# A change to a kernel

A Trainium2 kernel in Tile. Each change is traced through the code before it is run; then its result is given, and at the end why.

## The inputs

From the reference program:

~~~python
kernel_name = 'mk_adj_resnorm_d2_adj_64_36567a'
def setup_inputs(seed: int = 0):
    np.random.seed(seed)
    _w = jnp.asarray
    def _rec_inputs():
        import jax
        import jax.numpy as jnp
        _gk = jax.random.key(seed)
        x = -0.0002928 + 1 * jax.random.normal(jax.random.fold_in(_gk, 1), (8, 2048, 64), jnp.float32)
        _w = (1.0 + jnp.arange(2048, dtype=jnp.float32)) ** -0.5
        _w = _w / _w.mean()
        _pij = jnp.clip(0.00390625 * _w[:, None] * _w[None, :], 0.0, 1.0)
        _a = jax.random.uniform(jax.random.fold_in(_gk, 2), (2048, 2048)) < _pij
        _a = jnp.logical_or(_a, jnp.swapaxes(_a, -1, -2))
        _a = jnp.logical_or(_a, jnp.eye(2048, dtype=bool))
        _af = _a.astype(jnp.float32)
        _af = _af / jnp.maximum(_af.sum(-1, keepdims=True), 1.0)
        adj = _af
        return x, adj
    x, adj = _rec_inputs()
    def _L0_gnn_setup():
        import jax, jax.numpy as jnp
        import numpy as np
        key = jax.random.key(seed)
        ks = jax.random.split(key, 5)
        B, N, IN, OUT, K, D = (32, 2048, 64, 64, 3, 16)
        x = jax.random.normal(ks[0], (B, N, IN), dtype=jnp.float32)
        A = jax.random.uniform(ks[1], (N, N), dtype=jnp.float32)
        A = A / jnp.sum(A, axis=-1, keepdims=True)
        embedding = jax.random.normal(ks[2], (N, D), dtype=jnp.float32) * 0.3
        weight = jax.random.normal(ks[3], (D, K, IN, OUT), dtype=jnp.float32) * 0.1
        bias = jax.random.normal(ks[4], (D, OUT), dtype=jnp.float32) * 0.1
        return {'x': x, 'A': A, 'embedding': embedding, 'weight': weight, 'bias': bias}
    _L0_gnn_all = _L0_gnn_setup()
    _L0_gnn_in = {k: v for k, v in _L0_gnn_all.items() if k in ('embedding', 'weight', 'bias', )}
    del _L0_gnn_all
    def _L1_gnn_setup():
        import jax, jax.numpy as jnp
        import numpy as np
        CHEB_K = 3
        EMBED_DIM = 16
        DIM_IN = 64
        DIM_OUT = 64
        key = jax.random.key(seed)
        k1, k2, k3, k4, k5 = jax.random.split(key, 5)
        B, N, C, D = (32, 2048, DIM_IN, EMBED_DIM)
        x = jax.random.normal(k1, (B, N, C), dtype=jnp.float32)
        node_embeddings = jax.random.normal(k2, (N, D), dtype=jnp.float32)
        lap = jax.random.normal(k3, (N, N), dtype=jnp.float32) / jnp.sqrt(jnp.float32(N))
        weights_pool = jax.random.normal(k4, (D, CHEB_K + 1, C, DIM_OUT), dtype=jnp.float32) * 0.05
        bias_pool = jax.random.normal(k5, (D, DIM_OUT), dtype=jnp.float32) * 0.05
        return {'x': x, 'node_embeddings': node_embeddings, 'lap': lap, 'weights_pool': weights_pool, 'bias_pool': bias_pool}
    _L1_gnn_all = _L1_gnn_setup()
    _L1_gnn_in = {k: v for k, v in _L1_gnn_all.items() if k in ('node_embeddings', 'weights_pool', 'bias_pool', )}
    del _L1_gnn_all
    return {
        "x": x,
        "adj": adj,
        "L0_gnn_embedding": _L0_gnn_in["embedding"],
        "L0_gnn_weight": _L0_gnn_in["weight"],
        "L0_gnn_bias": _L0_gnn_in["bias"],
        "L1_gnn_node_embeddings": _L1_gnn_in["node_embeddings"],
        "L1_gnn_weights_pool": _L1_gnn_in["weights_pool"],
        "L1_gnn_bias_pool": _L1_gnn_in["bias_pool"],
    }
~~~

## The kernel

This version passes the check below.

~~~python
from contextlib import ExitStack
import concourse.bass as bass
import concourse.tile as tile
from concourse import mybir
from concourse.masks import make_identity
from concourse._compat import with_exitstack
F32 = mybir.dt.float32
F32R = mybir.dt.float32r
AF = mybir.ActivationFunctionType
ALU = mybir.AluOpType
AX = mybir.AxisListType
P = 128
N = 2048
B = 8
C = 64
D = 16
NJ = N // P
BC = B * C
NB = 256
NBLK = N // NB
SB = NB // P
BQ = BC // P
GROUPS = NB * B // P
LN_EPS = 1e-5
V0 = C // 2
V1 = C // 4
class Pinned:
    def __init__(self, tc, engine):
        self._tc, self._engine = tc, engine
    def __getattr__(self, name):
        f = getattr(self._engine, name)
        def call(*args, **kwargs):
            return self._tc.keep_in_program_order(f(*args, **kwargs))
        return call
@with_exitstack
def two_graph_layers(ctx: ExitStack, tc: tile.TileContext, x, x_t, adj_b, layers, out):
    nc = tc.nc
    PSUM = bass.MemoryType.PSUM
    pe, dve, act, pool = (Pinned(tc, e) for e in (nc.tensor, nc.vector, nc.scalar, nc.gpsimd))
    sp = Pinned(tc, nc.sync)
    const = ctx.enter_context(tc.tile_pool(name="const", bufs=1))
    feat = ctx.enter_context(tc.tile_pool(name="feat", bufs=1))
    stream = ctx.enter_context(tc.tile_pool(name="stream", bufs=4))
    wgt = ctx.enter_context(tc.tile_pool(name="wgt", bufs=1))
    two = ctx.enter_context(tc.tile_pool(name="two", bufs=2))
    one = ctx.enter_context(tc.tile_pool(name="one", bufs=1))
    four = ctx.enter_context(tc.tile_pool(name="four", bufs=4))
    small = ctx.enter_context(tc.tile_pool(name="small", bufs=2))
    dram = ctx.enter_context(tc.tile_pool(name="dram", bufs=1, space=bass.MemoryType.DRAM))
    ps_acc = ctx.enter_context(tc.tile_pool(name="ps_acc", bufs=2, space=PSUM))
    ps_big = ctx.enter_context(tc.tile_pool(name="ps_big", bufs=2, space=PSUM))
    def heads(t):
        return t.rearrange("p (b c) -> p b c", b=B)
    def big(name):
        return ps_big.tile([P, 2, 512], F32, tag="big", name=name)
    def copy(i, dst, src, scale=None):
        if i % 2:
            act.activation(dst, src, AF.Copy, scale=scale or 1.0)
        elif scale:
            dve.tensor_scalar(dst, src, scale, None, op0=ALU.mult)
        else:
            dve.tensor_copy(dst, src)
    X = [None] * NJ
    U = [None] * NJ
    def new_x(j):
        X[j] = feat.tile([P, BC], F32, tag=f"x{j}", name=f"x{j}")
        return X[j]
    for j in range(NJ):
        act.dma_start(out=new_x(j), in_=x[j * P:(j + 1) * P, :])
    def halves(a, h, lo):
        dve.tensor_copy(h, a)
        dve.tensor_tensor(lo, a, h.bitcast(F32), op=ALU.subtract)
        return h.bitcast(F32), lo.bitcast(F32)
    raw = []
    for li, (emb_t, _, _, bias) in enumerate(layers):
        e = two.tile([P, NB], F32, tag="acc", name="eraw")
        pool.dma_start(out=e, in_=emb_t.rearrange("d (c n) -> (d c) n", c=NBLK))
        b = four.tile([D, C], F32, tag="f2k", name="braw")
        pool.dma_start(out=b, in_=bias)
        raw.append((e, b))
    ident = const.tile([P, P], F32, tag="ident", name="ident")
    make_identity(nc, ident)
    eps = const.tile([P, 1], F32, tag="eps", name="eps")
    nc.vector.memset(eps, LN_EPS)
    mask = const.tile([P, 4], F32, tag="mask", name="mask")
    e01 = [const.tile([P, 2, NB], F32R, tag=f"e01{i}", name=f"e01{i}") for i in range(2)]
    es = [const.tile([P, NB], F32R, tag=f"es{i}", name=f"es{i}") for i in range(2)]
    bst = [const.tile([P, C], F32R, tag=f"bst{i}", name=f"bst{i}") for i in range(2)]
    s1 = const.tile([P, N], F32R, tag="s1", name="s1")
    for t in (*e01, *bst, *es, s1):
        nc.gpsimd.memset(t.bitcast(F32), 0.0)
    cst = const.tile([P, NJ], F32, tag="cst", name="cst")
    inv = const.tile([P, NJ], F32, tag="inv", name="inv")
    estk = []
    for li, (e, b) in enumerate(raw):
        hl = one.tile([P, 2, NB], F32R, tag="sq", name="hl")
        eh = halves(e, hl[:, 0, :], hl[:, 1, :])
        hb = four.tile([D, 2, C], F32R, tag="f2k", name="hb")
        bh = halves(b, hb[:, 0, :], hb[:, 1, :])
        ed = dram.tile([4 * D, N], F32, tag=f"ed{li}", name=f"ed{li}")
        for q in range(4):
            pool.dma_start(out=ed[q * D:(q + 1) * D, :].rearrange("d (c n) -> (d c) n", c=NBLK), in_=eh[q % 2])
            pool.dma_start(out=bst[li][q * D:(q + 1) * D, :].bitcast(F32), in_=bh[q // 2])
        if li == 1:
            for q in range(4):
                pool.dma_start(out=s1[q * D:(q + 1) * D, :].bitcast(F32),
                               in_=ed[(q // 2) * D:(q // 2 + 1) * D, :])
        estk.append(ed)
    dve.tensor_reduce(mask, ident.rearrange("p (q n b) -> p n q b", q=4, n=4), AX.XY, ALU.add)
    wd = {k: [dram.tile([P, 8, P], F32, tag=f"wd{k}{c}", name=f"wd{k[0]}{k[1]}{c}") for c in range(v // 8)]
          for k, v in {(0, 0): V0, (0, 1): V1, (1, 0): V0, (1, 1): V0}.items()}
    raw_weights = {}
    def load_weights(li, kk, c):
        part = slice(8 * c, 8 * c + 8)
        a = one.tile([P, 8, P], F32, tag="wraw", name="wraw")
        act.dma_start(out=a, in_=layers[li][1][kk][:, part, :])
        third = None
        if kk == 0:
            third = one.tile([P, 8, C], F32, tag="wthird", name="wthird")
            act.dma_start(out=third, in_=layers[li][2][:, part, :])
        raw_weights[li, kk, c] = a, third
    def split_weights(li, kk, c):
        a, third = raw_weights.pop((li, kk, c))
        if kk == 0:
            dve.tensor_tensor(a[:, :, 0:C], a[:, :, 0:C], third, op=ALU.subtract)
        s = one.tile([P, 8, P], F32R, tag="wsplit", name="wsplit")
        dve.tensor_copy(s, a)
        for r in (32, 96):
            dve.tensor_tensor(s[r:r + 32, :, :], a[r:r + 32, :, :], s[r:r + 32, :, :].bitcast(F32),
                              op=ALU.subtract)
        pool.dma_start(out=wd[li, kk][c], in_=s.bitcast(F32))
    bxd = {(li, j): dram.tile([NB * B, C], F32, tag=f"bx{li}{j}", name=f"bx{li}{j}")
           for li in range(2) for j in range(NBLK)}
    pd = {(li, j): dram.tile([P, GROUPS * C], F32, tag=f"pd{li}{j}", name=f"pd{li}{j}")
          for li in range(2) for j in range(NBLK)}
    x1d = [dram.tile([NB * B, C], F32, tag=f"x1d{j}", name=f"x1d{j}") for j in range(NBLK)]
    cd = [dram.tile([2, SB, P], F32, tag=f"cd{j}", name=f"cd{j}") for j in range(NBLK)]
    def rows_of(t):
        return t.rearrange("(s p) o -> p s o", p=P)
    class Stage:
        def __init__(self, n, li, kk, j):
            self.n, self.li, self.kk, self.j = n, li, kk, j
            self.half = (li, kk) == (0, 1)
            self.units = C // 2 if self.half else C
            self.e01 = e01[n % 2]
            self.t = None
        def load_e(self):
            queue = pool if self.n == 0 else sp
            cols = slice(self.j * NB, (self.j + 1) * NB)
            for h in range(2):
                queue.dma_start(out=self.e01[64 * h:64 * h + 64, h, :].bitcast(F32), in_=estk[self.li][:, cols])
            if self.half:
                sp.dma_start(out=es[self.j % 2][0:4 * D, :].bitcast(F32), in_=estk[1][:, cols])
            if (self.li, self.kk) == (1, 1):
                self.c = two.tile([P, 2, NB], F32, tag="c", name="c")
                sp.dma_start(out=self.c, in_=cd[self.j].rearrange("k s p -> k (s p)").partition_broadcast(P))
        def load_acc(self):
            self.acc = two.tile([P, GROUPS, C], F32, tag="acc", name="acc")
            if self.kk == 0:
                pool.dma_start(out=self.acc, in_=rows_of(bxd[self.li, self.j]))
            else:
                sp.dma_start(out=self.acc, in_=pd[self.li, self.j].rearrange("p (s o) -> p s o", o=C))
        def features(self):
            if self.t is None:
                self.t = two.tile([P, NB, B], F32, tag="t", name="t")
            return self.t
        def load_xt(self):
            t = self.features()
            sp.dma_start(out=t[0:C, :, :], in_=x_t[:, self.j * NB:(self.j + 1) * NB, :])
        def bias(self):
            ps = big("pb")
            for s in range(SB):
                pe.matmul(ps[:, s, 0:C], self.e01[:, 0, s * P:(s + 1) * P], bst[self.li], start=True, stop=True)
            for s in range(SB):
                j = SB * self.j + s
                bx = four.tile([P, BC], F32, tag="f2k", name="bx")
                dve.tensor_tensor(heads(bx), heads(X[j]), ps[:, s, None, 0:C].to_broadcast([P, B, C]), op=ALU.add)
                rows = bxd[self.li, self.j].rearrange("(n b) o -> n b o", b=B)[s * P:(s + 1) * P]
                pool.dma_start(out=rows, in_=heads(bx))
        def weights(self, g):
            if g % 4 == 0:
                self.ws = two.tile([P, 8, P], F32R, tag="wst", name="wst")
                sp.dma_start(out=self.ws.bitcast(F32), in_=wd[self.li, self.kk][g // 4])
            if g == 0:
                room = wgt.tile([P, NB * C], F32, tag="w", name="w")
                self.room = room[:, NB * self.units:]
                self.w = room[:, 0:NB * self.units].rearrange("p (n o) -> p n o", n=NB)
            ps = big("pw")
            psv = ps.rearrange("p a (u n) -> p (a u) n", n=NB)
            for i in range(4):
                pe.matmul(psv[:, i, :], self.ws[:, 2 * (g % 4) + i // 2, :], self.e01[:, i % 2, :],
                          start=True, stop=True)
            copy(g if not self.half else 1, self.w[:, :, 4 * g:4 * g + 4], psv.rearrange("p u n -> p n u"))
        def apply(self, c):
            ps = big("po")
            s0 = 4 * c
            t = self.t.rearrange("p n b -> p (n b)")
            for s in range(4):
                for q in range(4):
                    n0 = (s0 + s) * 16 + 4 * q
                    rows, nodes = slice(n0 * B, n0 * B + 32), slice(n0, n0 + 4)
                    if self.half:
                        for h in range(2):
                            r = slice(64 * h, 64 * h + 64)
                            pe.matmul(ps[32 * q:32 * q + 32, h, s * P:(s + 1) * P], t[r, rows],
                                      self.w[r, nodes, :].rearrange("p n o -> p (n o)"), start=True, stop=True)
                    else:
                        psv = ps.rearrange("p a (s x) -> p (a s) x", s=2)
                        pe.matmul(psv[32 * q:32 * q + 32, s, :], t[:, rows],
                                  self.w[:, nodes, :].rearrange("p n o -> p (n o)"), start=True, stop=True)
            acc = self.acc[:, s0:s0 + 4, :]
            for i in range(4):
                if self.half:
                    for h in range(2):
                        dst = acc[:, :, 32 * h:32 * h + 32]
                        src = ps[:, h, :].rearrange("p (s n o) -> p s n o", s=4, n=4)[:, :, i, :]
                        dve.scalar_tensor_tensor(dst, src, mask[:, i:i + 1], dst, op0=ALU.mult, op1=ALU.add)
                else:
                    src = ps.rearrange("p a (s n o) -> p (a s) n o", s=2, n=4)[:, :, i, :]
                    dve.scalar_tensor_tensor(acc, src, mask[:, i:i + 1], acc, op0=ALU.mult, op1=ALU.add)
        def post(self, part, s0=0, s1=GROUPS):
            a = self.acc[:, s0:s1, :]
            flat = a.rearrange("p s o -> p (s o)")
            g = s1 - s0
            if self.kk == 0:
                if part == 0:
                    pool.dma_start(out=pd[self.li, self.j], in_=flat)
                return
            if part == 0:
                mean = small.tile([P, GROUPS], F32, tag="mean", name="mean")[:, 0:g]
                dve.tensor_reduce(mean, a, AX.X, ALU.add)
                dve.tensor_scalar(mean, mean, 1.0 / C, None, op0=ALU.mult)
                dve.tensor_tensor(a, a, mean[:, :, None].to_broadcast([P, g, C]), op=ALU.subtract)
                self.sq = one.tile([P, GROUPS, C], F32, tag="sq", name="sq")[:, 0:g, :]
                act.activation(self.sq.rearrange("p s o -> p (s o)"), flat, AF.Square)
            elif part == 1:
                dev = small.tile([P, GROUPS], F32, tag="dev", name="dev")[:, 0:g]
                dve.tensor_reduce(dev, self.sq, AX.X, ALU.add)
                act.activation(dev, dev, AF.Sqrt, bias=eps, scale=1.0 / C)
                self.dev = dev
            else:
                rstd = small.tile([P, GROUPS], F32, tag="rstd", name="rstd")[:, 0:g]
                dve.reciprocal(rstd, self.dev)
                dve.tensor_tensor(a, a, rstd[:, :, None].to_broadcast([P, g, C]), op=ALU.mult)
                if self.li == 1:
                    rows = slice(self.j * NB * B + s0 * P, self.j * NB * B + s1 * P)
                    sp.dma_start(out=rows_of(out[rows, :]), in_=a)
                    return
                pool.dma_start(out=rows_of(x1d[self.j]), in_=a)
                nodes = x1d[self.j].rearrange("(n b) o -> n (b o)", b=B)
                for s in range(SB):
                    pool.dma_start(out=new_x(SB * self.j + s), in_=nodes[s * P:(s + 1) * P, :])
        def turn(self, k, slabs):
            ps = big("pt")
            psv = ps.rearrange("p a (q n) -> p (a q) n", n=P)
            for s in range(SB):
                for q in range(BQ):
                    pe.transpose(psv[:, s * BQ + q, :], slabs[SB * self.j + s][:, q * P:(q + 1) * P], ident)
            t = self.features()
            for s in range(SB):
                for par in range(2):
                    src = psv[64 * par:64 * par + 64, s * BQ:(s + 1) * BQ, :]
                    copy(s, t[64 * k:64 * k + 64, s * P:(s + 1) * P, par::2], src.rearrange("p q n -> p n q"))
        def graph(self):
            if self.kk == 0:
                return [(self.product_u(), self.end_u)]
            v = (self.turned(U, self.adjacency()), self.end_v)
            return [v] if self.li == 0 else [v, (self.turned(X, self.softmax()), self.end_z)]
        def adjacency(self):
            a = None
            for m in range(NJ):
                if m % 4 == 0:
                    a = stream.tile([P, 4, NB], F32, tag="a", name="a")
                    sp.dma_start(out=a, in_=adj_b[self.j][:, m:m + 4, :])
                yield a[:, m % 4, :]
        def softmax(self):
            for m in range(NJ):
                yield self.p[m // 2][:, m % 2, :]
        def product_u(self):
            self.acc_u = ps_acc.tile([P, SB, BC], F32, tag="acc", name="pu")
            for m, a in enumerate(self.adjacency()):
                for s in range(SB):
                    pe.matmul(self.acc_u[:, s, :], a[:, s * P:(s + 1) * P], X[m],
                              start=(m == 0), stop=(m == NJ - 1))
                    yield 2
        def end_u(self):
            for s in range(SB):
                j = SB * self.j + s
                U[j] = feat.tile([P, BC], F32, tag=f"u{j}", name=f"u{j}")
                copy(s, U[j], self.acc_u[:, s, :])
        def turned(self, stationary, moving):
            self.acc_t = ps_acc.tile([P, BQ, NB], F32, tag="acc", name="pv")
            for m, a in enumerate(moving):
                for q in range(BQ):
                    pe.matmul(self.acc_t[:, q, :], stationary[m][:, q * P:(q + 1) * P], a,
                              start=(m == 0 and q % 2 == 0), stop=(m == NJ - 1 and q % 2 == 1))
                    yield 1
        def end_v(self):
            t = self.features()
            for h in range(2 if self.half else 1):
                for par in range(2):
                    src = self.acc_t[64 * par:64 * par + 64, :, :].rearrange("p q n -> p n q")
                    copy(1 - h, t[64 * h:64 * h + 64, :, par::2], src, 2.0)
        def end_z(self):
            t = self.features()
            for par in range(2):
                r = slice(64 * par, 64 * par + 64)
                dve.tensor_tensor(t[64:128, :, par::2], self.acc_t[r, :, :].rearrange("p q n -> p n q"),
                                  self.c[r, 1, :, None].to_broadcast([64, NB, BQ]), op=ALU.mult)
        def scores(self, c):
            ps = big("ps")
            for i in range(2):
                m = 2 * c + i
                pe.matmul(ps[:, 0, i * NB:(i + 1) * NB], s1[:, m * P:(m + 1) * P], self.e01[:, 0, :],
                          start=True, stop=True)
            p = four.tile([P, 2, NB], F32, tag="f2k", name="p")
            dve.scalar_tensor_tensor(p, ps[:, 0, :].rearrange("p (m n) -> p m n", m=2), 0.0,
                                     self.c[:, 0, None, :].to_broadcast([P, 2, NB]),
                                     op0=ALU.max, op1=ALU.subtract)
            act.activation(p.rearrange("p m n -> p (m n)"), p.rearrange("p m n -> p (m n)"), AF.Exp)
            self.p[c] = p
        def scores_of_rows(self, s, h):
            ps = big("pr")
            for i in range(2):
                at = (2 * h + i) * 512
                pe.matmul(ps[:, i, :], es[self.j % 2][:, s * P:(s + 1) * P], s1[:, at:at + 512],
                          start=True, stop=True)
            dve.tensor_scalar(self.room[:, s * N + h * 1024:s * N + (h + 1) * 1024],
                              ps.rearrange("p a x -> p (a x)"), 0.0, None, op0=ALU.max)
        def statistics(self, s):
            j = SB * self.j + s
            r = self.room[:, s * N:(s + 1) * N]
            dve.tensor_reduce(cst[:, j:j + 1], r, AX.X, ALU.max)
            low = small.tile([P, 1], F32, tag="low", name="low")
            dve.tensor_scalar(low, cst[:, j:j + 1], -1.0, None, op0=ALU.mult)
            total = small.tile([P, 1], F32, tag="total", name="total")
            act.activation(r, r, AF.Exp, bias=low, accum_out=total)
            dve.reciprocal(inv[:, j:j + 1], total)
        def store_c(self):
            for k, a in enumerate((cst, inv)):
                pool.dma_start(out=cd[self.j][k].rearrange("s p -> p s"),
                               in_=a[:, SB * self.j:SB * self.j + SB])
    later = [(0, 1, c) for c in range(V1 // 8)] + [(1, k, c) for k in range(2) for c in range(V0 // 8)]
    stages = [Stage(n, n // 16, n // 8 % 2, n % 8) for n in range(32)]
    stages[0].load_e()
    for c in range(V0 // 8):
        load_weights(0, 0, c)
        split_weights(0, 0, c)
    plans = [{} for _ in stages]
    def put(n, i, f, *args):
        plans[n].setdefault(i, []).append((f, args))
    def spread(n, first, last, jobs):
        for i, job in enumerate(jobs):
            put(n, first + (last - first) * i // max(len(jobs) - 1, 1), *job)
    for n, st in enumerate(stages):
        late = n < 24
        weights = [(st.weights, g) for g in range(st.units // 4)]
        if st.half:
            spread(n + 1, 2, 18, weights)
        elif late:
            spread(n + 1, 2, 36, weights)
        else:
            spread(n, 50 if n == 24 else 24, 124, weights)
        if n + 1 < len(stages):
            if st.kk == 0:
                put(n + 1, 4, st.turn, 1, U)
            at = 20 if st.half else 38 if late else 12
            for c in range(4):
                put(n + 1, at + c + (8 * (c // 2) if st.half else 0), st.apply, c)
            for k in range(3):
                put(n + 1, at + (14 if st.half else 6) + 4 * k, st.post, k)
            put(n, 54 if 8 < n < 16 else 44 if n < 25 else 30, stages[n + 1].load_e)
        if st.kk == 0:
            put(*((n, 30) if n else (1, 1)), st.bias)
            if st.li == 0:
                put(n, 20, st.load_xt)
            else:
                put(n, 50, st.turn, 0, X)
        put(*((n, 48) if n else (1, 26)), st.load_acc)
        if st.half:
            for s in range(SB):
                for h in range(2):
                    put(n + 1, 36 + 12 * s + 4 * h, st.scores_of_rows, s, h)
                put(n + 1, 44 + 12 * s, st.statistics, s)
            put(n + 1, 62, st.store_c)
        if (st.li, st.kk) == (1, 1):
            st.p = [None] * 8
            for c in range(8):
                put(n, 40 + 8 * c, st.scores, c)
        if n < len(later):
            put(*((n, 10) if n else (n, 50)), load_weights, *later[n])
            put(n + 1, 0, split_weights, *later[n])
    for n, st in enumerate(stages):
        done = 0
        todo = sorted(plans[n])
        def catch_up():
            while todo and todo[0] <= done:
                for f, args in plans[n][todo.pop(0)]:
                    f(*args)
        for product, end in st.graph():
            for k in product:
                done += k
                catch_up()
            end()
        done = 1000
        catch_up()
    for c in range(4):
        stages[-1].apply(c)
        for k in range(3):
            stages[-1].post(k, 4 * c, 4 * c + 4)
def kernel(x, adj, L0_gnn_embedding, L0_gnn_weight, L0_gnn_bias,
           L1_gnn_node_embeddings, L1_gnn_weights_pool, L1_gnn_bias_pool):
    import numpy as np
    import concourse.bacc as bacc
    from concourse.bass_utils import run_bass_kernel_spmd
    def laid(a, shape, order, flat):
        return np.ascontiguousarray(np.asarray(a).reshape(shape).transpose(order)).reshape(flat)
    def four_times(a):
        return np.ascontiguousarray(np.repeat(a[:, None], 4, axis=1)).reshape(P, *a.shape[2:])
    arrays = {
        "x": laid(x, (B, N, C), (1, 0, 2), (N, BC)),
        "x_t": laid(x, (B, N, C), (2, 1, 0), (C, N, B)),
        "adj_b": laid(adj, (NBLK, NB, NJ, P), (0, 3, 2, 1), (NBLK, P, NJ, NB)),
    }
    for li, (emb, weight, bias) in enumerate((
            (L0_gnn_embedding, L0_gnn_weight, L0_gnn_bias),
            (L1_gnn_node_embeddings, L1_gnn_weights_pool, L1_gnn_bias_pool))):
        weight = np.asarray(weight)
        arrays[f"embt{li}"] = laid(emb, (N, D), (1, 0), (D, N))
        arrays[f"bias{li}"] = laid(bias, (D, C), (0, 1), (D, C))
        arrays[f"w{li}0"] = four_times(laid(weight[:, 0:2], (D, 2, C, V0, 2), (4, 0, 3, 1, 2), (2, D, V0, P)))
        arrays[f"w{li}2"] = four_times(laid(weight[:, 2], (D, C, V0, 2), (3, 0, 2, 1), (2, D, V0, C)))
        if li:
            arrays["w11"] = four_times(laid(weight[:, 2:4], (D, 2, C, V0, 2), (4, 0, 3, 1, 2), (2, D, V0, P)))
        else:
            arrays["w01"] = four_times(laid(weight[:, 2], (D, C, 2, V1, 2), (4, 0, 3, 2, 1), (2, D, V1, P)))
    nc = bacc.Bacc("TRN2", target_bir_lowering=False, num_devices=1, dynamic_dma_scratch_size=4096)
    ap = {name: nc.dram_tensor(f"in_{name}", a.shape, mybir.dt.from_np(a.dtype), kind="ExternalInput").ap()
          for name, a in arrays.items()}
    out = nc.dram_tensor("out", (N * B, C), F32, kind="ExternalOutput").ap()
    layers = [(ap[f"embt{li}"], (ap[f"w{li}0"], ap[f"w{li}1"]), ap[f"w{li}2"], ap[f"bias{li}"])
              for li in range(2)]
    with tile.TileContext(nc) as tc:
        two_graph_layers(tc, ap["x"], ap["x_t"], ap["adj_b"], layers, out)
    r = run_bass_kernel_spmd(nc, [{f"in_{name}": a for name, a in arrays.items()}], core_ids=[0])
    return laid(r.results[0]["out"], (N, B, C), (1, 0, 2), (B, N, C))
~~~

## The check

Each version is built for the chip and then run in the instruction-level simulator with its race detector on. The run must end, and the outputs must be finite and agree with the reference within bounds. A version can fail by a data race, a semaphore race, a deadlock, NaN or inf, wrong values, a read of memory that it has not written, or a refusal by the build. The simulator fills memory that was never written with NaN and refuses most reads of bytes that still belong to an earlier tile. Tile gives a tile its slot at its first write; tiles of one tag take their slots in the order in which the code first writes them, while other ready work may be reordered; a deadlock over slots is found when the kernel is built.

## Change 1, to the kernel above

~~~diff
--- before.py
+++ after.py
@@ -110,20 +110,20 @@
     wd = {k: [dram.tile([P, 8, P], F32, tag=f"wd{k}{c}", name=f"wd{k[0]}{k[1]}{c}") for c in range(v // 8)]
           for k, v in {(0, 0): V0, (0, 1): V1, (1, 0): V0, (1, 1): V0}.items()}
     raw_weights = {}
-    def load_weights(li, kk, c):
+    def load_weights(li, kk, c, room=None):
         part = slice(8 * c, 8 * c + 8)
-        a = one.tile([P, 8, P], F32, tag="wraw", name="wraw")
+        a = room[0] if room else one.tile([P, 8, P], F32, tag="wraw", name="wraw")
         act.dma_start(out=a, in_=layers[li][1][kk][:, part, :])
         third = None
         if kk == 0:
-            third = one.tile([P, 8, C], F32, tag="wthird", name="wthird")
+            third = room[1] if room else one.tile([P, 8, C], F32, tag="wthird", name="wthird")
             act.dma_start(out=third, in_=layers[li][2][:, part, :])
         raw_weights[li, kk, c] = a, third
-    def split_weights(li, kk, c):
+    def split_weights(li, kk, c, room=None):
         a, third = raw_weights.pop((li, kk, c))
         if kk == 0:
             dve.tensor_tensor(a[:, :, 0:C], a[:, :, 0:C], third, op=ALU.subtract)
-        s = one.tile([P, 8, P], F32R, tag="wsplit", name="wsplit")
+        s = room.bitcast(F32R) if room else one.tile([P, 8, P], F32R, tag="wsplit", name="wsplit")
         dve.tensor_copy(s, a)
         for r in (32, 96):
             dve.tensor_tensor(s[r:r + 32, :, :], a[r:r + 32, :, :], s[r:r + 32, :, :].bitcast(F32),
@@ -137,6 +137,23 @@
     cd = [dram.tile([2, SB, P], F32, tag=f"cd{j}", name=f"cd{j}") for j in range(NBLK)]
     def rows_of(t):
         return t.rearrange("(s p) o -> p s o", p=P)
+    class Ahead:
+        def __init__(self, bufs, new, load, order):
+            self.bufs, self.new, self.load = bufs, new, load
+            self.order, self.ready = list(order), []
+        def next(self):
+            while len(self.ready) < self.bufs and self.order:
+                t = self.new()
+                self.load(t, self.order.pop(0))
+                self.ready.append(t)
+            return self.ready.pop(0)
+    adj = Ahead(4, lambda: stream.tile([P, 4, NB], F32, tag="a", name="a"),
+                lambda t, jm: sp.dma_start(out=t, in_=adj_b[jm[0]][:, jm[1]:jm[1] + 4, :]),
+                [(j, m) for _ in range(4) for j in range(NBLK) for m in range(0, NJ, 4)])
+    wst = Ahead(2, lambda: two.tile([P, 8, P], F32R, tag="wst", name="wst"),
+                lambda t, c: sp.dma_start(out=t.bitcast(F32), in_=c),
+                [wd[k][c] for k in ((0, 0), (0, 1), (1, 0), (1, 1)) for _ in range(NBLK)
+                 for c in range((V1 if k == (0, 1) else V0) // 8)])
     class Stage:
         def __init__(self, n, li, kk, j):
             self.n, self.li, self.kk, self.j = n, li, kk, j
@@ -145,15 +162,14 @@
             self.e01 = e01[n % 2]
             self.t = None
         def load_e(self):
-            queue = pool if self.n == 0 else sp
             cols = slice(self.j * NB, (self.j + 1) * NB)
             for h in range(2):
-                queue.dma_start(out=self.e01[64 * h:64 * h + 64, h, :].bitcast(F32), in_=estk[self.li][:, cols])
+                pool.dma_start(out=self.e01[64 * h:64 * h + 64, h, :].bitcast(F32), in_=estk[self.li][:, cols])
             if self.half:
-                sp.dma_start(out=es[self.j % 2][0:4 * D, :].bitcast(F32), in_=estk[1][:, cols])
+                pool.dma_start(out=es[self.j % 2][0:4 * D, :].bitcast(F32), in_=estk[1][:, cols])
             if (self.li, self.kk) == (1, 1):
                 self.c = two.tile([P, 2, NB], F32, tag="c", name="c")
-                sp.dma_start(out=self.c, in_=cd[self.j].rearrange("k s p -> k (s p)").partition_broadcast(P))
+                pool.dma_start(out=self.c, in_=cd[self.j].rearrange("k s p -> k (s p)").partition_broadcast(P))
         def load_acc(self):
             self.acc = two.tile([P, GROUPS, C], F32, tag="acc", name="acc")
             if self.kk == 0:
@@ -179,8 +195,7 @@
                 pool.dma_start(out=rows, in_=heads(bx))
         def weights(self, g):
             if g % 4 == 0:
-                self.ws = two.tile([P, 8, P], F32R, tag="wst", name="wst")
-                sp.dma_start(out=self.ws.bitcast(F32), in_=wd[self.li, self.kk][g // 4])
+                self.ws = wst.next()
             if g == 0:
                 room = wgt.tile([P, NB * C], F32, tag="w", name="w")
                 self.room = room[:, NB * self.units:]
@@ -190,7 +205,7 @@
             for i in range(4):
                 pe.matmul(psv[:, i, :], self.ws[:, 2 * (g % 4) + i // 2, :], self.e01[:, i % 2, :],
                           start=True, stop=True)
-            copy(g if not self.half else 1, self.w[:, :, 4 * g:4 * g + 4], psv.rearrange("p u n -> p n u"))
+            copy(g, self.w[:, :, 4 * g:4 * g + 4], psv.rearrange("p u n -> p n u"))
         def apply(self, c):
             ps = big("po")
             s0 = 4 * c
@@ -231,11 +246,12 @@
                 dve.tensor_reduce(mean, a, AX.X, ALU.add)
                 dve.tensor_scalar(mean, mean, 1.0 / C, None, op0=ALU.mult)
                 dve.tensor_tensor(a, a, mean[:, :, None].to_broadcast([P, g, C]), op=ALU.subtract)
-                self.sq = one.tile([P, GROUPS, C], F32, tag="sq", name="sq")[:, 0:g, :]
-                act.activation(self.sq.rearrange("p s o -> p (s o)"), flat, AF.Square)
+                if s0 == 0:
+                    self.sq = one.tile([P, GROUPS, C], F32, tag="sq", name="sq")
+                act.activation(self.sq[:, s0:s1, :].rearrange("p s o -> p (s o)"), flat, AF.Square)
             elif part == 1:
                 dev = small.tile([P, GROUPS], F32, tag="dev", name="dev")[:, 0:g]
-                dve.tensor_reduce(dev, self.sq, AX.X, ALU.add)
+                dve.tensor_reduce(dev, self.sq[:, s0:s1, :], AX.X, ALU.add)
                 act.activation(dev, dev, AF.Sqrt, bias=eps, scale=1.0 / C)
                 self.dev = dev
             else:
@@ -244,7 +260,7 @@
                 dve.tensor_tensor(a, a, rstd[:, :, None].to_broadcast([P, g, C]), op=ALU.mult)
                 if self.li == 1:
                     rows = slice(self.j * NB * B + s0 * P, self.j * NB * B + s1 * P)
-                    sp.dma_start(out=rows_of(out[rows, :]), in_=a)
+                    (pool if s1 - s0 == GROUPS else sp).dma_start(out=rows_of(out[rows, :]), in_=a)
                     return
                 pool.dma_start(out=rows_of(x1d[self.j]), in_=a)
                 nodes = x1d[self.j].rearrange("(n b) o -> n (b o)", b=B)
@@ -270,8 +286,7 @@
             a = None
             for m in range(NJ):
                 if m % 4 == 0:
-                    a = stream.tile([P, 4, NB], F32, tag="a", name="a")
-                    sp.dma_start(out=a, in_=adj_b[self.j][:, m:m + 4, :])
+                    a = adj.next()
                 yield a[:, m % 4, :]
         def softmax(self):
             for m in range(NJ):
@@ -303,10 +318,12 @@
                     copy(1 - h, t[64 * h:64 * h + 64, :, par::2], src, 2.0)
         def end_z(self):
             t = self.features()
-            for par in range(2):
-                r = slice(64 * par, 64 * par + 64)
-                dve.tensor_tensor(t[64:128, :, par::2], self.acc_t[r, :, :].rearrange("p q n -> p n q"),
-                                  self.c[r, 1, :, None].to_broadcast([64, NB, BQ]), op=ALU.mult)
+            for half in range(SB):
+                n = slice(half * P, half * P + P)
+                for par in range(2):
+                    r = slice(64 * par, 64 * par + 64)
+                    dve.tensor_tensor(t[64:128, n, par::2], self.acc_t[r, :, n].rearrange("p q n -> p n q"),
+                                      self.c[r, 1, n, None].to_broadcast([64, P, BQ]), op=ALU.mult)
         def scores(self, c):
             ps = big("ps")
             for i in range(2):
@@ -343,9 +360,11 @@
     later = [(0, 1, c) for c in range(V1 // 8)] + [(1, k, c) for k in range(2) for c in range(V0 // 8)]
     stages = [Stage(n, n // 16, n // 8 % 2, n % 8) for n in range(32)]
     stages[0].load_e()
+    room = wgt.tile([P, NB * C], F32, tag="w", name="w")[:, 0:V0 // 8 * 2560].rearrange("p (c v x) -> p c v x", v=8, x=320)
     for c in range(V0 // 8):
-        load_weights(0, 0, c)
-        split_weights(0, 0, c)
+        load_weights(0, 0, c, (room[:, c, :, 0:P], room[:, c, :, 2 * P:2 * P + C]))
+    for c in range(V0 // 8):
+        split_weights(0, 0, c, room[:, c, :, P:2 * P])
     plans = [{} for _ in stages]
     def put(n, i, f, *args):
         plans[n].setdefault(i, []).append((f, args))
@@ -355,41 +374,44 @@
     for n, st in enumerate(stages):
         late = n < 24
         weights = [(st.weights, g) for g in range(st.units // 4)]
-        if st.half:
+        if n == 15:
+            spread(n, 44, 62, weights)
+        elif st.half:
             spread(n + 1, 2, 18, weights)
         elif late:
-            spread(n + 1, 2, 36, weights)
+            spread(n + 1, 1, 34, weights)
         else:
-            spread(n, 50 if n == 24 else 24, 124, weights)
+            spread(n, 52 if n == 24 else 28, 124, weights)
         if n + 1 < len(stages):
             if st.kk == 0:
-                put(n + 1, 4, st.turn, 1, U)
-            at = 20 if st.half else 38 if late else 12
+                put(n + 1, 37, st.turn, 1, U)
+            at, gap, posts = (6, 11, 26) if n == 15 else (20, 11, 42) if st.half else (42, 9, 56) if late else (10, 9, 24)
             for c in range(4):
-                put(n + 1, at + c + (8 * (c // 2) if st.half else 0), st.apply, c)
+                put(n + 1, at + gap * (c // 2), st.apply, c)
             for k in range(3):
-                put(n + 1, at + (14 if st.half else 6) + 4 * k, st.post, k)
+                put(n + 1, posts + (3 if late else 4) * k, st.post, k)
             put(n, 54 if 8 < n < 16 else 44 if n < 25 else 30, stages[n + 1].load_e)
         if st.kk == 0:
-            put(*((n, 30) if n else (1, 1)), st.bias)
+            put(*((n, 28) if n else (1, 0)), st.bias)
             if st.li == 0:
                 put(n, 20, st.load_xt)
             else:
-                put(n, 50, st.turn, 0, X)
+                put(n, 47, st.turn, 0, X)
         put(*((n, 48) if n else (1, 26)), st.load_acc)
         if st.half:
+            first = 20 if n == 14 else 36
             for s in range(SB):
                 for h in range(2):
-                    put(n + 1, 36 + 12 * s + 4 * h, st.scores_of_rows, s, h)
-                put(n + 1, 44 + 12 * s, st.statistics, s)
+                    put(n + 1, first + 6 * s + 3 * h, st.scores_of_rows, s, h)
+                put(n + 1, first + 6 + 6 * s, st.statistics, s)
             put(n + 1, 62, st.store_c)
         if (st.li, st.kk) == (1, 1):
             st.p = [None] * 8
             for c in range(8):
                 put(n, 40 + 8 * c, st.scores, c)
         if n < len(later):
-            put(*((n, 10) if n else (n, 50)), load_weights, *later[n])
-            put(n + 1, 0, split_weights, *later[n])
+            put(*((n, 10) if n else (1, 20)), load_weights, *later[n])
+            put(*((n + 1, 0) if n else (1, 60)), split_weights, *later[n])
     for n, st in enumerate(stages):
         done = 0
         todo = sorted(plans[n])
@@ -404,10 +426,13 @@
             end()
         done = 1000
         catch_up()
-    for c in range(4):
-        stages[-1].apply(c)
-        for k in range(3):
-            stages[-1].post(k, 4 * c, 4 * c + 4)
+    last = stages[-1]
+    for i in range(4 + 3):
+        if i < 4:
+            last.apply(i)
+        for k in (2, 1, 0):
+            if 0 <= i - 1 - k < 4:
+                last.post(k, 4 * (i - 1 - k), 4 * (i - k))
 def kernel(x, adj, L0_gnn_embedding, L0_gnn_weight, L0_gnn_bias,
            L1_gnn_node_embeddings, L1_gnn_weights_pool, L1_gnn_bias_pool):
     import numpy as np
~~~

### Trace

1. Hunks in order.
 - `load_weights`/`split_weights` take an optional `room`; otherwise they use `one` (bufs=1), tags "wraw", "wthird", "wsplit".
 - New `Ahead`: `adj` over tag "a" (4 slots), `wst` over tag "wst" (2 slots), both loaded on `sp`.
 - `load_e` DMAs all go to `pool`.
 - `weights`: takes `wst.next()`, and copies alternate engines for half stages too.
 - `post`: one "sq" tile sliced by `s0:s1`; a full output store moves to `pool`.
 - `adjacency`: takes `adj.next()`.
 - `end_z`: split into two node halves.
 - Prologue: layer 0 chunks are staged in a "w" tile.
 - Plan positions change for weights, turn, apply, post, bias, scores, statistics, and for loading and splitting `later`.
 - Tail: apply and post pipelined over 7 trips.

2. Prologue room. "w" has NB*C = 16384 floats; V0//8*2560 = 10240 are used, as 4 chunks of 8 x 320. Columns 0:128 hold a, 128:256 the split, 256:320 the third. These are disjoint and inside 320. Each chunk is DMA'd before `split_weights` reads it, and `pool.dma_start(out=wd[li, kk][c], in_=s.bitcast(F32))` reads columns that `tensor_copy` wrote. The next "w" tile is first written by stage 0's `weights` in plan 1, after all of these in the code, so slot reuse has earlier readers only. The F32 to F32R bitcast keeps element size. Closed.

3. `adj`. Call 1 makes 4 tiles and pops one. Call 2 comes at m=4, after the four yields of tile 1 were consumed, and makes tile 5 in tile 1's slot; its readers are already emitted. A middle call is the same: at most 3 ready tiles plus the new one. The order list is 4 x 8 x 4 = 128, and 32 stages each call 4 times in the same (kk, j) order. At the end `self.order` is empty and `ready` drains. Closed.

4. `wst`. Two slots; call i makes tile i+1 while tile i-1's matmuls (g%4 up to 3) are already emitted. Counts: V0 = 32 gives 4 chunks against 16 groups; V1 = 16 gives 2 chunks against 8 groups. Does the prefetch read a `wd` chunk before its split? Call 31 falls in plan 8 and prefetches wd(0,1)[0]; that split is planned at (1,60). The layer 1 chunks, `later[2..9]`, split in plans 3 to 10, long before plan 16. Closed as to DRAM order.

5. Plan order for n=15. Stage 14's weights run at (15, 2..18), its apply at 20 and 31, its scores at 20, 23, 26, 29 and statistics at 26 and 32. Stage 15's `weights` at 44 takes the single "w" slot after them. Its e01 was loaded at (14,54). Stage 15's post part 2 in plan 16 is at 32, so `X[14]` is renewed before product_u reaches m=14, at done = 56. Closed.

6. Loading and splitting `later`:
 `put(*((n, 10) if n else (1, 20)), load_weights, *later[n])`
 `put(*((n + 1, 0) if n else (1, 60)), split_weights, *later[n])`
 `later[0]` = (0,1,0) and `later[1]` = (0,1,1), since V1//8 = 2.
 - n=0: load of (0,1,0) at (1,20), split at (1,60).
 - n=1: load of (0,1,1) at (1,10), split at (2,0).
 - n=2: load of (1,0,0) at (2,10), split at (3,0).
 So plan 1 emits: at 10, load (0,1,1); at 20, load (0,1,0); at 60, split (0,1,0). Plan 2 at 0 emits split (0,1,1). Are positions 20 and 60 reached within stage 1? `product_u` yields 2 for 16 x 2 matmuls, 64 in all, so yes, and in sorted order.

7. Is there room for two live "wraw" tiles? None of these calls passes `room`, so each does `one.tile([P, 8, P], F32, tag="wraw", ...)` and `one` has bufs=1. Call the tile of (0,1,1) A and that of (0,1,0) B. A is first written by its `act.dma_start` at 10, so A takes the slot first. B's DMA at 20 needs A's release. A's last access is in `split_weights(0,1,1)`: `dve.tensor_copy(s, a)` and the two subtracts, at (2,0).

8. Could the DVE do A's split before B's? `dve` is a `Pinned`, whose call is `keep_in_program_order`. B's split at (1,60) precedes A's at (2,0) on the DVE. B's `tensor_copy` reads B, so it waits for B's DMA. The chain is: B's DMA waits for A's release; A's release waits for A's split; A's split stands behind B's split; B's split waits for B's DMA. That closes a cycle. Tag order puts A first, so the scheduler cannot swap A and B; `act` is pinned too.

9. Does another slot or branch relieve it? kk is 1 in both, so "wthird" plays no part. "wsplit" is only taken inside the split. "wraw" is not used in the prologue, which uses `room`; with bufs=1 no other buffer exists for it. In the code before the change, loads stood at (0,50) and (1,10) with a split at (1,0) between them; the new positions remove that alternation. The cycle stands on every schedule.

10. Remaining places. `end_z`: slices of 128 nodes, two halves, cover 256; broadcast [64, P, BQ] matches. "sq" in the tail: one tile with disjoint slices, written by the Square before its reduce. Tail "dev": k=2 of one chunk is emitted before k=1 of the next, with two slots. `load_e` on `pool`: stage 17's load at (16,44) overwrites e01[1] after stage 15's weights in plan 15. Half-stage copies on DVE read PSUM and write SBUF, legal per the Trainium skill's PSUM page (VectorE reads PSUM). No earlier refusal appears.

11. Forecast: the first and certain fault is the "wraw" order inversion in stage 1: two live tiles on one slot, with the later tile's consumer pinned ahead of the earlier tile's consumer. Slots are assigned as the kernel is built, so a deadlock should be reported there, before any value is computed.

Verdict before the run: it deadlocks (chance of passing: 3 in 100).

### Result

The version deadlocked.

~~~text
DeadlockException: Deadlock detected!
Tile wraw_429 (needed by I-430, InstDMACopy from kernel.py::33) is waiting for a slot of tag 'wraw' (without tag= or offset=, a tile's tag is its name) of pool 'one' (bufs=1); all of that tag's slots are held by wraw_388.
Tile pw_476 (needed by I-477, InstMatmult from kernel.py::33) is waiting for a slot of tag 'big' of pool 'ps_big' (bufs=2); all of that tag's slots are held by pw_442, pw_469.
Tile a_557 (needed by I-558, InstDMACopy from kernel.py::33) is waiting for a slot of tag 'a' (without tag= or offset=, a tile's tag is its name) of pool 'stream' (bufs=4); all of that tag's slots are held by a_320, a_335, a_411, a_482.
If the tiles on a line above must be live at the same time, raise bufs= for their tag or give some of them another tag.
  line 468, in kernel: with tile.TileContext(nc) as tc:
~~~

## Trying a fix

Steps 6 to 8 found it: wraw_388 is the chunk loaded at (1,10), wraw_429 the one loaded at (1,20). The lines for pw_476 and a_557 are likely its backlog. Each chunk must be split before the next loads, so every chunk gets positions 20 and 60.

~~~diff
--- before.py
+++ after.py
@@ -411,6 +411,6 @@
                 put(n, 40 + 8 * c, st.scores, c)
         if n < len(later):
-            put(*((n, 10) if n else (1, 20)), load_weights, *later[n])
-            put(*((n + 1, 0) if n else (1, 60)), split_weights, *later[n])
+            put(n + 1, 20, load_weights, *later[n])
+            put(n + 1, 60, split_weights, *later[n])
     for n, st in enumerate(stages):
         done = 0
~~~

Plans 1 to 10 now each load one chunk at 20 and split it at 60, so a "wraw" tile's readers always precede the next load. The last split, in plan 10, precedes the layer 1 weight reads; the (0,1) chunks are split in plans 1 and 2, before the prefetch in plan 8. No space is added. The remaining risk is a race or order fault elsewhere in the large change, which the deadlock hid; the recounted slots show none. Chance of passing: 86 in 100.

The patched version passed the check.

The pass confirms that splitting each chunk before the next load removes the cycle; the patched version was not run on a chip. It cures the fault. It also moves the eight layer 1 chunks, which had no fault: their loads stood at (n, 10), ahead of a split at (n + 1, 0), and now both fall within one plan. The code accounts for the lines on pw_476 and a_557: the stuck load I-430 is issued through the pinned `act`, so the odd-`g` `copy` calls emitted after it cannot free their "big" tiles, and the PE then stops and keeps the "a" tiles held. The wait on "big" is also a second way round the cycle, because the split of wraw_388 stands on the DVE behind even-`g` copies that need those matmuls. No hunk was tested alone.

## Why change 1 failed

Two rules decide the case. The check's statement gives slots by first write in code order; `Pinned` keeps the instructions issued through it in program order on each engine. On a tag of one slot, the next tile's first write waits for the last use of the tile before it. If that use in turn waits for that write, through pinned order or through data, neither can start. Emitting the last use before that write rules this out. Before the change, the split at (1, 0) kept that order.

On a chip. The build stops while the instructions are being ordered, so no program exists and nothing reaches a chip.

The trace in hindsight. The forecast was right, and by the real cause. Step 6 decided it by expanding the conditional positions for n = 0 and n = 1; steps 7 and 8 closed the cycle.

Step 4's "Call 31" holds only when calls are counted from zero, whereas step 3 counts from one: the first call makes two tiles, stages 0 to 7 use 8 x 4 = 32, and the 32nd call, in plan 8, loads the first chunk of (0,1). The closure stands.

The trace named no second fault. It did not foresee the message's lines on the "big" and "a" tags. The patched version keeps the other edits, so its pass leaves their closures unrefuted.

To carry over. When loads and their consuming splits are moved between plan positions, expand any first-trip special case and check that no use of a tile waits for the first write of the later tile that takes over its slot. It is enough that every use of the earlier tile is emitted before that write.
